# A change to a kernel

A Trainium2 kernel in raw Bass. Each change is traced through the code before it is run; then its result is given, and at the end why.

## The inputs

From the reference program:

~~~python
kernel_name = 'mk_conv_preact_d2_conv_nhwc256_9af07e'
~~~

The reference program's inputs, by name, type and shape:

~~~text
x: float32 [16, 112, 112, 256]
L0_conv_kernel: float32 [3, 3, 256, 1]
L1_conv_ca_w1: float32 [16, 256]
L1_conv_ca_w2: float32 [256, 16]
L1_conv_lsa_w: float32 [7, 7, 2, 1]
L1_conv_A: float32 [1, 16]
L1_conv_d_w: float32 [1, 1]
L1_conv_d_b: float32 [1]
L1_conv_B_w: float32 [16, 1]
L1_conv_B_b: float32 [16]
L1_conv_C_w: float32 [16, 1]
L1_conv_C_b: float32 [16]
L1_conv_bn_gamma: float32 [256]
L1_conv_bn_beta: float32 [256]
~~~

## The kernel

This version passes the check below. Parts that the changes do not touch are left out, as marked.

~~~python
import concourse.bass as bass
from concourse import mybir
from contextlib import ExitStack
def binary_conv_then_gated_ssm_block(
    nc: bass.Bass,
    x_d: bass.AP,
    conv_k_d: bass.AP,
    w1_d: bass.AP,
    w2_d: bass.AP,
    lsa_d: bass.AP,
    A_d: bass.AP,
    d_w_d: bass.AP,
# ... lines 13 to 20 left out
):
# ... lines 22 to 27 left out
    P = 128
    NB, H, W, C = x_d.shape
    HW = H * W
    NJ = C // P
    GS = C // 32
    RS = 16
    NS = H // RS
    SP = RS * W
    NT = SP // P
    TG = NT // 2
    TP = TG * P
    RT = TP // W
    HB = RT // 2 * W
    NTILE = NS * NJ * 2
# ... lines 42 to 55 left out
    assert HB * 2 == TP and NT % 2 == 0 and NB % GI == 0
    x1_d = nc.dram_tensor("x1_scratch", (NB, NJ, P, HW), fp32, kind="Internal").ap()
    feat_d = nc.dram_tensor("feat_scratch", (2, NB, HW), fp32, kind="Internal").ap()
# ... lines 59 to 62 left out
    with ctx:
        def sb(name, shape, dt=fp32):
            return ctx.enter_context(nc.sbuf_tensor(name, shape, dt))
        def pb(name, shape, dt=fp32):
            return ctx.enter_context(nc.psum_tensor(name, shape, dt))
        def sem(name):
            return ctx.enter_context(nc.semaphore(name))
        xt = sb("xt", [P, NJ, HW])
        stage = sb("stage", [P, 4 * SP])
        xin = [stage[:, b * SP:(b + 1) * SP].rearrange("p (t c) -> p t c", c=C) for b in range(3)]
        xm = [stage[:, 3 * SP + b * TP:3 * SP + (b + 1) * TP] for b in range(2)]
# ... lines 74 to 81 left out
        SQ = TP // 4
        srow = [hsum[:, SP // 2 + b * 2 * SQ:SP // 2 + (b + 1) * 2 * SQ].rearrange("p (a n) -> p a n", a=2)
                for b in range(2)]
        scratch = sb("scratch", [P, 4 * TP], fp16)
        packed, low_p = ([scratch[:, (2 * k + b) * TP:(2 * k + b + 1) * TP] for b in range(2)] for k in range(2))
# ... lines 87 to 89 left out
        kval = sb("kval", [P, NJ, 9])
        ident = sb("ident", [P, P])
        groups = sb("groups", [P, P])
        over_c = sb("over_c", [P, 32])
        lowsum_p = sb("lowsum_p", [P, NJ, NS])
        ones3 = sb("ones3", [3, P], bf16)
        w1 = sb("w1", [P, NJ, NRED])
        w2 = sb("w2", [NRED, C])
        xsum_p = sb("xsum_p", [P, NJ, 2 * NS])
        x1max_p = sb("x1max_p", [P, NJ, 2 * NS])
        x1sq_p = sb("x1sq_p", [P, NJ, NS])
        xsum = sb("xsum", [P, NJ])
        mean0 = sb("mean0", [P, NJ])
        nmean0 = sb("nmean0", [P, NJ])
        st = sb("st", [P, 16, NJ])
        fc_in = sb("fc_in", [P, NJ, 2])
        hid2 = sb("hid2", [NRED, 2])
        hid = sb("hid", [NRED, 1])
        cur = sb("cur", [P, 2, NJ])
# ... lines 109 to 115 stand in the diff
        bank = [psum[:, b * 1024:(b + 1) * 1024] for b in range(4)]
        turn = bank[0:2]
        tile_ps = bank[2]
        max_ps = [bank[3][:, 0:512], bank[3][:, 512:1024]]
        grp_ps = tile_ps[:, 1008:1008 + NJ]
        st_ps = tile_ps[:, 1000:1000 + 2 * NJ]
        hid_ps = tile_ps[0:NRED, 960:962]
        gate_ps = tile_ps[:, 980:980 + NJ]
        x_strips = x_d.rearrange("b h w c -> b (h w) c")
        out_strips = out_d.rearrange("b h w c -> b (h w) c")
        def strip(t, j, s):
            return t[:, j, s * SP:(s + 1) * SP]
        NU = H2 // RT
        assert NU == NS and NTILE == 4 * NU and NU >= 4
        def unit_px(u, part):
            p0 = part * H2 * W + u * TP
            return p0, p0 + TP
        def unit_part(j, u, part):
            p0, p1 = unit_px(u, part)
            return xt[:, j, p0:p1]
        def unit(j, u):
            return xt[:, j, :].rearrange("p (a n) -> p a n", a=2)[:, :, u * TP:(u + 1) * TP]
# ... lines 138 to 151 left out
        dcol = sb("dcol", [P, 2])
        states = sb("states", [P, GI])
        lsa = sb("lsa", [H, KS * KS * 2])
        shifts = sb("shifts", [H, H + KS - 1])
        params_in = sem("params_in")
        lsa_in = sem("lsa_in")
        p2_params = sem("p2_params")
        consts_made = sem("consts_made")
        taps_made = sem("taps_made")
        x_in = [sem(f"x_in{b}") for b in range(3)]
        turned = sem("turned")
        evacuated = sem("evacuated")
        xsum_made = sem("xsum_made")
        grp_made = sem("grp_made")
        mean_steps = sem("mean_steps")
        sign_steps = sem("sign_steps")
        signs_made = sem("signs_made")
        unpack_in = sem("unpack_in")
        unpack_steps = sem("unpack_steps")
# ... lines 171 to 177 stand in the diff
        var_made = sem("var_made")
        ln_made = sem("ln_made")
        rstd_made = sem("rstd_made")
        fc_in_made = sem("fc_in_made")
        hid_made = sem("hid_made")
        hid_in = sem("hid_in")
        gate_made = sem("gate_made")
        gexp_in = sem("gexp_in")
        gexp_made = sem("gexp_made")
        gate_in = sem("gate_in")
        g_in = [sem(f"g_in{b}") for b in range(4)]
        gated = sem("gated")
        maxed = sem("maxed")
        sum_out = [sem(f"sum_out{b}") for b in range(2)]
        max_turned = sem("max_turned")
# ... lines 193 to 198 stand in the diff
        ST_STEPS = ST1 + ST2 + ST3 + ST5 + ST6
        NP = 2 * NU
# ... lines 201 to 206 stand in the diff
            return (n + ring - 1 - b) // ring
        with nc.Block() as block:
            @block.sync
            def _(sp):
                def load_x(i, p):
                    p0, p1 = unit_px(p // 2, p % 2)
                    sp.dma_start(xin[p % 3], x_strips[i, p0:p1, :].rearrange("(p t) c -> p t c", t=TG)
                                 ).then_inc(x_in[p % 3], 16)
                def load_next_x(i, p):
                    sp.wait_ge(turned, i * NTILE + 2 * (p - 3) + 2)
                    load_x(i, p)
                def load_g(i, c):
                    sp.dma_start(xg[c % 4], x1_d[i, :, :, c * TP:(c + 1) * TP].rearrange("j c n -> c j n")
                                 ).then_inc(g_in[c % 4], 16)
                def load_next_g(i, c):
# ... lines 222 to 241 stand in the diff
                    load_x(0, p)
                for p in range(3, NP):
                    load_next_x(0, p)
                for src, col in ((A_d[0, :], 0), (B_w_d[:, 0], 1), (B_b_d, 2), (C_w_d[:, 0], 3), (C_b_d, 4)):
                    for i in range(GI):
                        sp.dma_start(scol[i * NST:(i + 1) * NST, col:col + 1],
                                     src.rearrange("(n o) -> n o", o=1)).then_inc(p2_params, 16)
                for src, col in ((d_w_d[0, :], 0), (d_b_d, 1)):
                    sp.dma_start(dcol[:, col:col + 1],
                                 src.rearrange("(n o) -> n o", o=1).broadcast_to([P, 1])).then_inc(p2_params, 16)
                sp.dma_start(lsa[:, :], lsa_d.broadcast_to([H, KS * KS * 2])).then_inc(lsa_in, 16)
                def image(i):
                    more, channels = i + 1 < NB, i >= 1
                    if more:
                        sp.wait_ge(turned, i * NTILE + NTILE)
# ... lines 257 to 294 stand in the diff
            @block.gpsimd
            def _(pool):
                steps = Steps(pool, consts_made, 0)
                steps(nc.gpsimd.memset(ident[:, :], 0.0))
                steps(nc.gpsimd.affine_select(out=ident[:, :], in_=ident[:, :], compare_op=ALU.not_equal, fill=1.0,
                                              base=0, pattern=[[-1, P]], channel_multiplier=1))
                steps(nc.gpsimd.memset(groups[:, :], 1.0))
                view = groups[:, :].rearrange("p (g c) -> p g c", c=GS)
                steps(nc.gpsimd.affine_select(out=view, in_=view, compare_op=ALU.is_ge, fill=0.0,
                                              base=0, pattern=[[-GS, P // GS], [0, GS]], channel_multiplier=1))
                steps(nc.gpsimd.affine_select(out=view, in_=view, compare_op=ALU.is_ge, fill=0.0,
                                              base=GS - 1, pattern=[[GS, P // GS], [0, GS]], channel_multiplier=-1))
                steps(nc.gpsimd.memset(ones3[:, :], 1.0))
                steps(nc.gpsimd.memset(signs_raw[:, :], HALF))
                steps(nc.gpsimd.memset(over_c[:, :], 1.0 / C))
            @block.scalar
            def _(act):
                nc.scalar.preload_act_table_set("natural_log_exp_and_others")
# ... lines 313 to 322 stand in the diff
                    nc.scalar.activation(dst, src, ACT.Identity,
                                         accum_out=xsum_p[:, j, 2 * u + part:2 * u + part + 1]).then_inc(evacuated, 1)
                def pack(i, k, first):
                    u, j = divmod(k, NJ)
                    act.wait_ge(convolved, i * (NU * NJ) + k + 1)
                    if not (first and k < 2):
                        act.wait_ge(added, i * NTILE + 2 * k - 2)
                    nc.scalar.activation(packed[k % 2].rearrange("p (b n) -> p b n", b=2),
# ... lines 331 to 337 stand in the diff
                                         ACT.Square, bias=nmean0[:, j:j + 1],
                                         accum_out=x1sq_p[:, j, u:u + 1]).then_inc(squared, 1)
                def inverse_deviation(i):
                    act.wait_ge(var_made, i + 1)
                    nc.scalar.activation(st[:, 6, :], st[:, 5, :], ACT.Ln).then_inc(ln_made, 1)
                    act.wait_ge(ln_made, i + 1)
                    nc.scalar.activation(st[:, 7, :], st[:, 6, :], ACT.Exp, scale=-0.5).then_inc(rstd_made, 1)
                def hidden(i):
                    act.wait_ge(hid_made, i + 1)
                    nc.scalar.activation(hid2[:, :], hid_ps, ACT.Relu, accum_out=hid[:, 0:1]).then_inc(hid_in, 1)
                def gate_exp(i):
                    act.wait_ge(gexp_in, i + 1)
                    nc.scalar.activation(st[:, 12, :], st[:, 11, :], ACT.Exp).then_inc(gexp_made, 1)
                def apply_gate(i, c, resident=False):
                    b = c % 4
                    if c == 0:
                        act.wait_ge(gate_in, i + 1)
                    if resident and c >= 4:
                        act.wait_ge(maxed, i * NP + c - 3)
                        act.wait_ge(summed, i * NP + c - 3)
                    if not resident:
                        act.wait_ge(g_in[b], i * (16 * turns(b, 4, NP)) + 16 * (c // 4 + 1))
                    for j in range(NJ):
                        src = xt[:, j, c * TP:(c + 1) * TP] if resident else xg[b][:, j, :]
# ... lines 362 to 367 stand in the diff
                    if c % 2 == 0:
                        act.wait_ge(sum_out[b], i * (16 * turns(b, 2, NS)) + 16 * (s // 2) + 1)
                    nc.scalar.activation(srow[b][:, c % 2, :], sum_ps(c), ACT.Identity).then_inc(averaged, 1)
                for n in range(NTILE):
                    evacuate(0, n, False)
                def image(i):
                    first, more, channels = i == 0, i + 1 < NB, i >= 1
                    for h in range(NP):
                        u, j = divmod(h, NJ)
                        if h >= 4 and more:
                            evacuate(i + 1, 2 * (h - 4), True)
                        pack(i, h, first)
                        if h >= 5 and channels:
# ... lines 381 to 388 stand in the diff
                            square(i, u - 1, j, first)
                        if h == 1 and channels:
                            gate_exp(i - 1)
                        if h >= 3 and channels:
                            apply_gate(i - 1, h - 3)
                    def evacuate_next(n):
                        if more:
                            evacuate(i + 1, 4 * (NU - 2) + n, True)
                    evacuate_next(0)
                    evacuate_next(1)
                    if channels:
                        average(i - 1, 9)
                    evacuate_next(2)
# ... lines 402 to 421 stand in the diff
                    apply_gate(NB - 1, c, True)
# ... lines 423 to 428 stand in the diff
                dve.wait_ge(consts_made, 8)
                steps = Steps(dve, taps_made, 0)
                steps(nc.vector.tensor_scalar(kval[:, :, :], kraw[:, :, :], 0.0, 4.0, ALU.is_ge, ALU.mult))
                steps(nc.vector.tensor_scalar(kval[:, :, :], kval[:, :, :], -2.0, None, ALU.add))
                steps(nc.vector.tensor_reduce(border[:, :], kval[:, :, :], AX, ALU.add))
                steps(nc.vector.tensor_scalar(border[:, :], border[:, :], -HALF, None, ALU.mult))
                for j in range(NJ):
                    for t in range(9):
                        steps(nc.vector.tensor_scalar(taps[:, j, t, :], ident[:, :], kval[:, j, t:t + 1], None, ALU.mult))
                def sums_of_x(i):
                    dve.wait_ge(evacuated, i * NTILE + NTILE)
                    nc.vector.tensor_reduce(xsum[:, :], xsum_p[:, :, :], AX, ALU.add).then_inc(xsum_made, 1)
                def mean_of_x(i):
                    steps = Steps(dve, mean_steps, i * 2)
                    dve.wait_ge(grp_made, i + 1)
                    steps(nc.vector.tensor_scalar(mean0[:, :], grp_ps, 1.0 / (GS * HW), None, ALU.mult))
                    steps(nc.vector.tensor_scalar(nmean0[:, :], mean0[:, :], -1.0, None, ALU.mult))
                def compare(dst, rows_of, j, op1, v):
                    r0, r1 = rows_of
                    return nc.vector.tensor_scalar(dst, xt[:, j, r0 * W:r1 * W].rearrange("p (h w) -> p h w", w=W),
                                                   mean0[:, j:j + 1], v, ALU.is_ge, op1)
                def make_signs(i, u, j):
# ... lines 451 to 463 left out
                    nc.vector.scalar_tensor_tensor(
                        rows, xt[:, j, r0 * W:(r0 + RT) * W].rearrange("p (h w) -> p h w", w=W),
                        mean0[:, j:j + 1], rows, ALU.is_ge, ALU.add).then_inc(signs_made, 1)
                def add_convolution(i, u, j):
                    k = 2 * u + j
                    b = k % 2
                    base = i * (3 * NU * NJ) + 3 * k
                    dve.wait_ge(unpack_in, i * (NU * NJ) + k + 1)
                    nc.vector.tensor_scalar(low_p[b], packed[b], ROUND, ROUND, ALU.add, ALU.subtract
                                            ).then_inc(unpack_steps, 1)
                    dve.wait_ge(unpack_steps, base + 1)
                    nc.vector.tensor_tensor(packed[b], packed[b], low_p[b], ALU.subtract).then_inc(unpack_steps, 1)
                    nc.vector.tensor_scalar(low_p[b], low_p[b], 1.0 / PACK, 0.0, ALU.mult, ALU.add,
                                            accum_out=lowsum_p[:, j, u:u + 1]).then_inc(unpack_steps, 1)
                    for part, conv in enumerate((packed[b], low_p[b])):
                        hold(dve, unpack_steps, base + 2 + part)
                        px = unit_part(j, u, part)
                        nc.vector.tensor_tensor_reduce(
                            out=px, in0=conv, in1=px, scale=1.0, scalar=-3.0e38, op0=ALU.add, op1=ALU.max,
                            accum_out=x1max_p[:, j, 2 * u + part:2 * u + part + 1]).then_inc(added, 1)
                m1, e2, d, var, rs, t, xmean = (st[:, k, :] for k in (2, 3, 4, 5, 7, 8, 10))
                def image_sums(i):
                    steps = Steps(dve, st_steps, i * ST_STEPS)
                    dve.wait_ge(added, i * NTILE + NTILE)
                    steps(nc.vector.tensor_reduce(st[:, 9, :], x1max_p[:, :, :], AX, ALU.max))
                    steps(nc.vector.tensor_reduce(t, packsum_p[:, :, :], AX, ALU.add))
                    steps(nc.vector.tensor_tensor(t, t, xsum[:, :], ALU.add))
                    dve.wait_ge(unpack_steps, i * (3 * NU * NJ) + 3 * NU * NJ)
# ... lines 492 to 497 stand in the diff
                    assert steps.n == ST1
                def image_variance(i):
                    steps = Steps(dve, st_steps, i * ST_STEPS + ST1)
                    dve.wait_ge(st_made, i + 1)
                    steps(nc.vector.tensor_scalar(m1, st_ps[:, 0:NJ], 1.0 / (GS * HW), None, ALU.mult))
                    steps(nc.vector.tensor_scalar(e2, st_ps[:, NJ:2 * NJ], 1.0 / (GS * HW), None, ALU.mult))
                    steps(nc.vector.tensor_tensor(d, m1, xmean, ALU.subtract))
                    steps(nc.vector.tensor_tensor(d, d, d, ALU.mult))
                    steps(nc.vector.tensor_tensor(var, e2, d, ALU.subtract))
                    steps(nc.vector.tensor_scalar(var, var, 0.0, EPS, ALU.max, ALU.add))
                    dve.sem_inc(var_made, 1)
                    assert steps.n == ST2
                def attention_inputs(i):
                    steps = Steps(dve, st_steps, i * ST_STEPS + ST1 + ST2)
                    dve.wait_ge(rstd_made, i + 1)
                    steps(nc.vector.tensor_tensor(t, var, rs, ALU.mult))
                    steps(nc.vector.tensor_tensor(t, t, rs, ALU.mult))
                    steps(nc.vector.tensor_scalar(t, t, -0.5, 1.5, ALU.mult, ALU.add))
# ... lines 516 to 526 left out
                    dve.sem_inc(gexp_in, 1)
                    assert steps.n == ST5
                def image_gate(i):
                    steps = Steps(dve, st_steps, i * ST_STEPS + ST1 + ST2 + ST3 + ST5)
                    dve.wait_ge(gexp_made, i + 1)
                    steps(nc.vector.tensor_scalar(st[:, 13, :], st[:, 12, :], 1.0, None, ALU.add))
                    steps(nc.vector.reciprocal(st[:, 14, :], st[:, 13, :]))
                    steps(nc.vector.tensor_tensor(cur[:, 1, :], rs, st[:, 14, :], ALU.mult))
                    steps(nc.vector.tensor_scalar(cur[:, 0, :], m1, -1.0, None, ALU.mult))
                    steps(nc.vector.tensor_copy(par[:, bass.ds(i, 1), :],
                                                cur[:, :, :].rearrange("p (o a) j -> p o (a j)", o=1)))
                    steps(nc.vector.tensor_tensor(gbias[:, :], cur[:, 0, :], cur[:, 1, :], ALU.mult))
                    dve.sem_inc(gate_in, 1)
                    assert steps.n == ST6
                def max_halves(i, c):
                    dve.wait_ge(gated, i * NP + c + 1)
                    if c >= 2:
                        dve.wait_ge(max_turned, i * NRED_STEPS + 2 * (c - 1))
                    nc.vector.tensor_tensor(xm[c % 2], xg[c % 4][:, 0, :], xg[c % 4][:, 1, :], ALU.max
# ... lines 546 to 565 stand in the diff
                        u, j = divmod(h, NJ)
                        if u + 2 < NU:
                            make_signs(i, u + 2, j)
                        if h >= 4 and channels:
# ... lines 570 to 575 stand in the diff
                        if h == 1 and channels:
                            image_gate(i - 1)
# ... lines 578 to 584 stand in the diff
                        mean_of_x(i + 1)
                        for h in range(4):
# ... lines 587 to 600 stand in the diff
                for c in range(NP):
                    if c + 1 < NP:
                        max_halves(NB - 1, c + 1)
                    reduce_blocks(NB - 1, c)
            @block.tensor
# ... lines 606 to 612 stand in the diff
                    if n > 4 * (NU - 2):
                        pe.wait_ge(evacuated, i * NTILE + n - 1)
                    elif not first:
                        pe.wait_ge(evacuated, i * NTILE + n)
                    for t in range(TG):
                        ins = nc.tensor.transpose(turned_ps(n)[:, t * P:(t + 1) * P],
                                                  xin[b][:, t, j * P:(j + 1) * P], ident[:, :])
                    ins.then_inc(turned, 1)
                def group_sums(i):
                    pe.wait_ge(xsum_made, i + 1)
                    nc.tensor.matmul(grp_ps, groups[:, :], xsum[:, :], start=True, stop=True).then_inc(grp_made, 1)
                def stat_sums(i, more):
                    pe.wait_ge(sums_made, i + 1)
                    if more:
                        pe.wait_ge(xsum_made, i + 2)
                    nc.tensor.matmul(st_ps, groups[:, :], st[:, 0:2, :].rearrange("p a j -> p (a j)"),
                                     start=True, stop=True).then_inc(st_made, 1)
                def hidden(i):
                    pe.wait_ge(fc_in_made, i + 1)
                    for j in range(NJ):
                        ins = nc.tensor.matmul(hid_ps, w1[:, j, :], fc_in[:, j, :], start=j == 0, stop=j == NJ - 1)
                    ins.then_inc(hid_made, 1)
                def gate(i):
                    pe.wait_ge(hid_in, i + 1)
                    for j in range(NJ):
                        ins = nc.tensor.matmul(gate_ps[:, j:j + 1], w2[:, j * P:(j + 1) * P], hid[:, :],
                                               start=True, stop=True)
                    ins.then_inc(gate_made, 1)
                def channel_sums(i, c):
                    pe.wait_ge(gated, i * NP + c + 1)
                    for j in range(NJ):
                        for q in range(4):
                            ins = nc.tensor.matmul(sum_ps(c)[32 * q:32 * (q + 1), :], over_c[:, :],
                                                   xg[c % 4][:, j, q * SQ:(q + 1) * SQ],
                                                   start=j == 0, stop=j == NJ - 1)
# ... lines 648 to 665 stand in the diff
                    blocks_back(i, c)
                def image(i):
                    first, more, channels = i == 0, i + 1 < NB, i >= 1
                    for h in range(NP):
                        u, j = divmod(h, NJ)
                        n = 2 * (h - 4)
                        pe.wait_ge(signs_made, i * NP + 2 * min(u + 1, NU - 1) + j + 1)
                        if not (first and h < 2):
                            pe.wait_ge(unpack_in, i * NP + h - 1)
                        if h == 0 and i >= 2:
                            pe.wait_ge(averaged, (i - 2) * NP + 11)
                        if h == 4 and i >= 2:
                            pe.wait_ge(averaged, (i - 2) * NP + NP)
                        if h >= 6 and channels:
                            pe.wait_ge(averaged, (i - 1) * NP + h - 5)
                        for t in range(9):
                            if t == 5 and h >= 4 and more:
                                turn_tile(i + 1, n)
                            dh, dw = divmod(t, 3)
                            for b in range(2):
                                r = u * RT + b * (RT // 2) + dh
                                moving = signs[:, j, r:r + RT // 2, dw:dw + W]
                                ins = nc.tensor.matmul(turn[h % 2][:, b * 512:b * 512 + HB], taps[:, j, t, :],
                                                       moving, start=t == 0, stop=t == 8)
# ... lines 690 to 696 stand in the diff
                            if channels:
# ... lines 698 to 703 stand in the diff
                            blocks_back(i - 1, h - 5)
                        if h >= 4 and more:
                            turn_tile(i + 1, n + 1)
                    def turn_next(n):
                        if more:
                            turn_tile(i + 1, 4 * (NU - 2) + n)
                    if channels or more:
                        turn_next(0)
                        pe.wait_ge(unpack_in, i * NP + NP)
                        turn_next(1)
                    if channels:
                        channels_late(i - 1, 9)
                    turn_next(2)
                    turn_next(3)
                    if channels:
                        channels_late(i - 1, 10)
                    for n in range(4, 8):
                        turn_next(n)
# ... lines 722 to 739 stand in the diff
        NQ = NB * NPQ
        assert NQ <= SP and NB * W <= SP
        pix = [piece(k, NQ) for k in range(5)]
        scan_in = [[piece(3 * b + k, TC) for k in range(3)] for b in range(2)]
        decay, bm, hs = ([piece(k + b, TC) for b in range(2)] for k in (6, 8, 10))
        cm = [stage[:, 3 * SP:4 * SP], hsum]
        yrow = [piece(12, TC, GI), piece(13, TC, GI)]
        carry = sb("carry", [P, 1])
        bands = stage[0:H, 0:KS * 2 * H].rearrange(
            "p (d k h) -> p d k h", d=KS, k=2)
        WQ = W + KS - 1
        fpad = [xc[k][0:H, :, :].rearrange("p j n -> p (j n)")[:, 0:NB * WQ].rearrange("p (b w) -> p b w", w=WQ)
                for k in range(2)]
        s_out, y_in = (signs_raw[0:H, 2 * k * SP:2 * (k + 1) * SP].bitcast(fp32)[:, 0:NB * W] for k in range(2))
        assert NB * WQ <= NJ * SP
        split = stage[0:H, SP:3 * SP].bitcast(bf16)[:, 0:3 * NB * W].rearrange(
            "p (k n) -> p k n", k=3)
        p2_consts = sem("p2_consts")
        feat_in = sem("feat_in")
# ... lines 759 to 785 left out
        with nc.Block() as block:
            def store_y(sp, n):
                g, c = divmod(n, NCH)
                sp.wait_ge(y_evac, n + 1)
                sp.dma_start(y_d[g * GI:(g + 1) * GI, c * TC:(c + 1) * TC], yrow[n % 2]).then_inc(y_out[n % 2], 16)
            def evac_y(act, n):
# ... lines 792 to 794 left out
                nc.scalar.activation(yrow[n % 2].rearrange("p (b n) -> p b n", b=4),
                                     y_ps, ACT.Identity).then_inc(y_evac, 1)
            @block.sync
            def _(sp):
                sp.dma_start(pix[0].rearrange("p (b q) -> p b q", b=NB),
                             feat_d[0, :, :].rearrange("b (p q) -> p b q", p=P)).then_inc(feat_in, 16)
                sp.wait_ge(pads_made, 2)
                for k in range(2):
                    sp.dma_start(fpad[k][:, :, PAD:PAD + W],
                                 feat_d[k, :, :].rearrange("b (h w) -> h b w", w=W)).then_inc(conv_in, 16)
# ... lines 805 to 809 left out
                for g in range(NGRP):
                    for c in range(NCH):
# ... lines 812 to 815 left out
                        for k, src in ((0, feat_d[0]), (1, ssm_d[0]), (2, ssm_d[1])):
# ... lines 817 to 832 left out
            def _(pool):
# ... lines 834 to 854 left out
            def _(act):
# ... lines 856 to 881 left out
            def _(dve):
# ... lines 883 to 904 left out
                for dh in range(KS):
                    for m in range(2 * KS):
                        dw, k = divmod(m, 2)
# ... lines 908 to 942 left out
            def _(pe):
# ... lines 944 to 971 left out
        def load_slot(sp, arrived, i, s):
            sp.dma_start(slots[s], x1_d[i, :, :, s * SP:(s + 1) * SP].rearrange("j c n -> c j n")
# ... lines 974 to 1000 left out
        with nc.Block() as block:
            @block.sync
            def _(sp):
# ... lines 1004 to 1015 left out
            def _(pe):
# ... lines 1017 to 1022 left out
            def _(act):
# ... lines 1024 to 1036 left out
            def _(dve):
                dve.sem_inc(u_made3, U3)
                with dve.Fori(0, NIT) as it:
                    for n in range(NN):
                        h, s = divmod(n, NS)
# ... lines 1042 to 1101 left out
        with nc.Block() as block:
            @block.sync
            def _(sp):
                for s in range(NS):
                    sp.sem_inc(arrived4[s], 32)
                def step(it, more):
                    for n in range(NN):
                        h, s = divmod(n, NS)
                        sp.wait_ge(staged, it * (NN * TG) + (n + 1) * TG + E4)
# ... lines 1111 to 1122 left out
            def _(pe):
                def spread(it, n, first=False):
                    pe.wait_ge(arrived4[n % NS], it * 64 + 32 * (n // NS + 1))
                    if not first:
# ... lines 1127 to 1130 left out
                def step(it, more):
                    for n in range(NN):
# ... lines 1133 to 1135 left out
                        for k in range(TG):
                            if k != 3:
                                pe.wait_ge(staged, it * (NN * TG) + n * TG + (k if k > 3 else k + 1))
                            for v in range(2):
                                for j in range(NJ):
                                    block_in = slots[n % NS][:, j, :].rearrange("c (p t) -> c t p", t=NT)[:, 2 * k + v, :]
                                    last = nc.tensor.transpose(
                                        out_ps[k % 4][:, v * C + j * P:v * C + (j + 1) * P], block_in, ident[:, :])
# ... lines 1144 to 1150 left out
            def _(act):
# ... lines 1152 to 1162 left out
                def step(it, more):
                    for n in range(NN):
# ... lines 1165 to 1167 left out
                        for k in range(TG):
                            act.wait_ge(turned4, it * (NN * TG) + n * TG + k + 1)
                            nc.scalar.activation(outs[n % 2][:, 2 * k:2 * k + 2, :].rearrange("p t c -> p (t c)"),
                                                 out_ps[k % 4], ACT.Identity).then_inc(staged, 1)
# ... lines 1172 to 1177 left out
            def _(dve):
                def make_u(it, n, first=False):
# ... lines 1180 to 1185 left out
                    if not first:
# ... lines 1187 to 1238 left out
~~~

## The check

Each version is built for the chip and then run in the instruction-level simulator with its race detector on. The run must end, and the outputs must be finite and agree with the reference within bounds. A version can fail by a data race, a semaphore race, a deadlock, NaN or inf, wrong values, a read of memory that it has not written, or a refusal by the build. The simulator fills memory that was never written with NaN and refuses most reads of bytes that still belong to an earlier tile. The race detector takes semaphore waits and drains, with what follows from them, as order. Queue order serves between TensorE's matmuls and transposes, except in the row-tile case below; on another engine it does not order a compute instruction's write after an earlier compute instruction's read, whatever the distance. It also counts as data races, when nothing orders them, two engines on one PSUM bank and 32-partition quadrant, reads included; two matmuls from different row tiles of one tiling mode into one bank and quadrant; and two Pool instructions in which different Q7 cores both read or both write the same 16 partitions, the cores being counted from each operand's start partition. A wait on an engine's compute instruction covers its earlier compute instructions. Most reads of SBUF or PSUM bytes last written under another tensor's name are refused, padding included.

## Change 1, to the kernel above

~~~diff
--- before.py
+++ after.py
@@ -109,7 +109,8 @@
         gbias = sb("gbias", [P, NJ])
         par = sb("par", [P, NB, 2 * NJ])
         bnsum = sb("bnsum", [P, NB, 2 * NJ])
-        pmax = sb("pmax", [P, 2 * NS, TG])
+        pmax = sb("pmax", [P, 2 * NS * TG])
+        pmax_rows = sb("pmax_rows", [2 * NS * TG, P])
         gammas = sb("gammas", [P, NJ])
         betas = sb("betas", [P, NJ])
         psum = pb("psum", [P, 8 * 512])
@@ -171,7 +172,7 @@
         convolved = sem("convolved")
         added = sem("added")
         squared = sem("squared")
-        stored = [sem(f"stored{u}") for u in range(NU)]
+        stored = [[sem(f"stored{u}_{j}") for j in range(NJ)] for u in range(NU)]
         sums_made = sem("sums_made")
         st_made = sem("st_made")
         st_steps = sem("st_steps")
@@ -193,6 +194,8 @@
         reduced = sem("reduced")
         summed = sem("summed")
         averaged = sem("averaged")
+        rows_turned = sem("rows_turned")
+        rows_made = sem("rows_made")
         feats_out = sem("feats_out")
         SIGN_STEPS = 2 * NJ + NJ * NU
         ST1, ST2, ST3, ST5, ST6 = 7, 6, 8, 1, 6
@@ -201,6 +204,10 @@
         NRED_STEPS = 2 * NP
         def sum_ps(c):
             return (tile_ps if c >= 11 else turn[0 if c >= 9 else c % 2])[:, 0:SQ]
+        def tile(n):
+            u, part, j = n // 4, n // 2 % 2, n % 2
+            return (u, j, part) if u == NU - 1 else (u, part, j)
+        rows_ps = max_ps[1][0:2 * NS * TG, 384:384 + P]
         def turned_ps(n):
             return turn[1] if n >= 4 * (NU - 2) and n % 2 else tile_ps
         def turns(b, ring, n):
@@ -222,20 +229,18 @@
                     sp.wait_ge(maxed, i * NP + c - 3)
                     sp.wait_ge(summed, i * NP + c - 3)
                     load_g(i, c)
-                def store(i, u):
-                    sp.wait_ge(added, i * NTILE + 4 * (u + 1))
-                    for part in range(2):
-                        p0, p1 = unit_px(u, part)
-                        sp.dma_start(x1_d[i, :, :, p0:p1].rearrange("j c n -> c j n"),
-                                     xt[:, :, p0:p1]).then_inc(stored[u], 16)
+                def store(i, u, j):
+                    sp.wait_ge(added, i * NTILE + 4 * u + 2 * j + 2)
+                    sp.dma_start(x1_d[i, j, :, :].rearrange("c (a n) -> c a n", a=2)[:, :, u * TP:(u + 1) * TP],
+                                 unit(j, u)).then_inc(stored[u][j], 16)
                 def sums_out(i, s):
                     sp.wait_ge(averaged, i * NP + 2 * s + 2)
                     sp.dma_start(feat_d[0, i, s * SP:(s + 1) * SP].rearrange("(a q n) -> q a n", a=2, q=4),
                                  srow[s % 2][0:P:32, :, :]).then_inc(sum_out[s % 2], 16)
                 def max_out(i):
-                    sp.wait_ge(reduced, i * NRED_STEPS + NRED_STEPS)
-                    sp.dma_start(feat_d[1, i, :].rearrange("(s p t) -> p s t", s=2 * NS, p=P),
-                                 pmax[:, :, :]).then_inc(feats_out, 16)
+                    sp.wait_ge(rows_made, i + 1)
+                    sp.dma_start(feat_d[1, i, :].rearrange("(b p) -> b p", p=P), pmax_rows[:, :]
+                                 ).then_inc(feats_out, 16)
                 for dst, src in ((kraw, conv_k_d), (w1, w1_d), (w2, w2_d), (gammas, gamma_d), (betas, beta_d)):
                     sp.dma_start(dst[:], src).then_inc(params_in, 16)
                 for p in range(3):
@@ -257,38 +262,45 @@
                         for p in range(3):
                             load_x(i + 1, p)
                     if i >= 2:
+                        sums_out(i - 2, NS - 2)
                         sums_out(i - 2, NS - 1)
-                        max_out(i - 2)
                     if channels:
                         for u in range(NU):
-                            sp.wait_ge(stored[u], i * 32)
+                            for j in range(NJ):
+                                sp.wait_ge(stored[u][j], i * 16)
+                        if i >= 2:
+                            sp.wait_ge(maxed, (i - 1) * NP)
+                            sp.wait_ge(summed, (i - 1) * NP)
                         for c in range(4):
                             load_g(i - 1, c)
                     for h in range(NP):
-                        if h >= 2 and h % 2 == 0:
-                            store(i, h // 2 - 1)
+                        if h >= 1:
+                            store(i, (h - 1) // 2, (h - 1) % 2)
                         if h >= 4 and more:
                             load_next_x(i + 1, h - 1)
                         if h >= 5 and channels:
                             load_next_g(i - 1, h - 1)
+                        if h == 4 and i >= 2:
+                            max_out(i - 2)
                         if h >= 6 and h % 2 == 0 and channels:
                             sums_out(i - 1, (h - 6) // 2)
                     if more:
                         load_next_x(i + 1, NP - 1)
-                    store(i, NU - 1)
+                    store(i, NU - 1, NJ - 1)
                     if channels:
                         load_next_g(i - 1, NP - 1)
                         sums_out(i - 1, 4)
-                        sums_out(i - 1, 5)
                 for i in range(NB):
                     image(i)
+                sums_out(NB - 2, NS - 2)
                 sums_out(NB - 2, NS - 1)
                 max_out(NB - 2)
                 for s in range(NS):
                     sums_out(NB - 1, s)
                 max_out(NB - 1)
                 for u in range(NU):
-                    sp.wait_ge(stored[u], 32 * NB)
+                    for j in range(NJ):
+                        sp.wait_ge(stored[u][j], 16 * NB)
                 sp.wait_ge(feats_out, 16 * NB + 1)
                 for b in range(2):
                     sp.wait_ge(sum_out[b], NB * 16 * turns(b, 2, NS) + 1)
@@ -313,10 +325,10 @@
                 for b in range(2):
                     act.sem_inc(sum_out[b], 1)
                 def evacuate(i, n, reuse):
-                    u, part, j = n // 4, n // 2 % 2, n % 2
-                    if reuse and n % 4 == 0:
-                        act.wait_ge(stored[u], i * 32)
-                        act.wait_ge(squared, i * (NU * NJ) - NU * NJ + NJ * (u + 1))
+                    u, part, j = tile(n)
+                    if reuse:
+                        act.wait_ge(stored[u][j], i * 16)
+                        act.wait_ge(squared, (i - 1) * NP + NJ * u + j + 1)
                     act.wait_ge(turned, i * NTILE + n + 1)
                     dst = unit_part(j, u, part).rearrange("c (p t) -> c p t", t=TG)
                     src = turned_ps(n)[:, 0:TP].rearrange("c (t p) -> c p t", t=TG)
@@ -331,7 +343,7 @@
                                          banks(turn[k % 2], HB), ACT.Identity, bias=border[:, j:j + 1],
                                          accum_out=packsum_p[:, j, u:u + 1]).then_inc(unpack_in, 1)
                 def square(i, u, j, first):
-                    act.wait_ge(added, i * NTILE + 4 * (u + 1))
+                    act.wait_ge(added, i * NTILE + 4 * u + 2 * j + 2)
                     if not (first and u == 0 and j == 0):
                         act.wait_ge(squared, i * (NU * NJ) + u * NJ + j)
                     nc.scalar.activation(squares.rearrange("p (a n) -> p a n", a=2), unit(j, u),
@@ -362,6 +374,10 @@
                         ins = nc.scalar.activation(xg[b][:, j, :], src, ACT.Identity, bias=gbias[:, j:j + 1],
                                                    scale=cur[:, 1, j:j + 1])
                     ins.then_inc(gated, 1)
+                def max_rows(i):
+                    act.wait_ge(rows_turned, i + 1)
+                    act.wait_ge(feats_out, i * 16 + 1)
+                    nc.scalar.activation(pmax_rows[:, :], rows_ps, ACT.Identity).then_inc(rows_made, 1)
                 def average(i, c):
                     s, b = c // 2, c // 2 % 2
                     act.wait_ge(summed, i * NP + c + 1)
@@ -381,8 +397,13 @@
                             average(i - 1, h - 5)
                         if h >= 4 and more:
                             evacuate(i + 1, 2 * (h - 4) + 1, True)
-                        if h < 2 and i >= 2:
-                            average(i - 2, NP - 2 + h)
+                        if h == 0 and i >= 2:
+                            average(i - 2, 11)
+                            average(i - 2, 12)
+                        if h == 1 and i >= 2:
+                            average(i - 2, 13)
+                        if h == 3 and i >= 2:
+                            max_rows(i - 2)
                         if h == 0 and channels:
                             hidden(i - 1)
                         if u >= 1:
@@ -402,20 +423,23 @@
                     evacuate_next(3)
                     if channels:
                         average(i - 1, 10)
-                    for j in range(NJ):
-                        square(i, NU - 1, j, first)
-                    for n in range(4, 8):
-                        evacuate_next(n)
+                    square(i, NU - 1, 0, first)
+                    evacuate_next(4)
+                    evacuate_next(5)
+                    square(i, NU - 1, 1, first)
+                    evacuate_next(6)
+                    evacuate_next(7)
                     if channels:
                         apply_gate(i - 1, 11)
-                        average(i - 1, 11)
                         apply_gate(i - 1, 12)
                         apply_gate(i - 1, 13)
                     inverse_deviation(i)
                 for i in range(NB):
                     image(i)
-                average(NB - 2, NP - 2)
-                average(NB - 2, NP - 1)
+                average(NB - 2, 11)
+                average(NB - 2, 12)
+                average(NB - 2, 13)
+                max_rows(NB - 2)
                 hidden(NB - 1)
                 gate_exp(NB - 1)
                 for c in range(NP):
@@ -423,6 +447,7 @@
                     if c >= 1:
                         average(NB - 1, c - 1)
                 average(NB - 1, NP - 1)
+                max_rows(NB - 1)
             @block.vector
             def _(dve):
                 dve.wait_ge(params_in, 80)
@@ -492,6 +517,8 @@
                     steps(nc.vector.tensor_reduce(st[:, 15, :], lowsum_p[:, :, :], AX, ALU.add))
                     steps(nc.vector.scalar_tensor_tensor(st[:, 0, :], st[:, 15, :], 1.0 - PACK, t, ALU.mult, ALU.add))
                     steps(nc.vector.tensor_copy(xmean, mean0[:, :]))
+                    if i >= 1:
+                        reduce_blocks(i - 1, 10)
                     dve.wait_ge(squared, i * (NS * NJ) + NS * NJ)
                     steps(nc.vector.tensor_reduce(st[:, 1, :], x1sq_p[:, :, :], AX, ALU.add))
                     dve.sem_inc(sums_made, 1)
@@ -546,20 +573,18 @@
                                             ).then_inc(maxed, 1)
                 def reduce_blocks(i, c):
                     if c == 0:
-                        dve.wait_ge(feats_out, i * 16 + 1)
+                        if i >= 1:
+                            dve.wait_ge(rows_turned, i)
                     for q in range(2):
                         t0, t1 = 4 * q, min(4 * q + 4, TG)
                         dve.wait_ge(max_turned, i * NRED_STEPS + 2 * c + q + 1)
-                        nc.vector.tensor_reduce(pmax[:, c, t0:t1],
+                        nc.vector.tensor_reduce(pmax[:, c * TG + t0:c * TG + t1],
                                                 max_ps[q][:, 0:(t1 - t0) * P].rearrange("p (t c) -> p t c", c=P),
                                                 AX, ALU.max).then_inc(reduced, 1)
                 sums_of_x(0)
                 mean_of_x(0)
                 for h in range(4):
                     make_signs(0, h // 2, h % 2)
-                def channels_last(i, c):
-                    max_halves(i, c)
-                    reduce_blocks(i, c)
                 def image(i):
                     more, channels = i + 1 < NB, i >= 1
                     for h in range(NP):
@@ -570,6 +595,8 @@
                             max_halves(i - 1, h - 4)
                         if h >= 5 and channels:
                             reduce_blocks(i - 1, h - 5)
+                        if h == 1 and i >= 2:
+                            reduce_blocks(i - 2, 13)
                         add_convolution(i, u, j)
                         if h == 0 and channels:
                             gate_argument(i - 1)
@@ -578,7 +605,6 @@
                     if channels:
                         max_halves(i - 1, 10)
                         reduce_blocks(i - 1, 9)
-                        reduce_blocks(i - 1, 10)
                     image_sums(i)
                     if more:
                         sums_of_x(i + 1)
@@ -587,14 +613,17 @@
                             make_signs(i + 1, h // 2, h % 2)
                     image_variance(i)
                     if channels:
-                        channels_last(i - 1, 11)
+                        max_halves(i - 1, 11)
+                        max_halves(i - 1, 12)
                     attention_inputs(i)
                     if channels:
-                        channels_last(i - 1, 12)
-                        channels_last(i - 1, 13)
+                        reduce_blocks(i - 1, 11)
+                        reduce_blocks(i - 1, 12)
+                        max_halves(i - 1, 13)
                 dve.sem_inc(feats_out, 1)
                 for i in range(NB):
                     image(i)
+                reduce_blocks(NB - 2, 13)
                 gate_argument(NB - 1)
                 image_gate(NB - 1)
                 max_halves(NB - 1, 0)
@@ -606,7 +635,8 @@
             def _(pe):
                 pe.wait_ge(consts_made, 8)
                 def turn_tile(i, n, first=False):
-                    p, j = divmod(n, 2)
+                    u, part, j = tile(n)
+                    p = 2 * u + part
                     b = p % 3
                     if j == 0:
                         pe.wait_ge(x_in[b], i * (16 * turns(b, 3, NP)) + 16 * (p // 3 + 1))
@@ -648,18 +678,23 @@
                     ins.then_inc(summed, 1)
                 def blocks_back(i, c):
                     pe.wait_ge(maxed, i * NP + c + 1)
+                    if c == 0 and i >= 1:
+                        pe.wait_ge(rows_made, i)
                     for q in range(2):
                         if c >= 1:
                             pe.wait_ge(reduced, i * NRED_STEPS + 2 * c + q - 1)
                         for t in range(4 * q, min(4 * q + 4, TG)):
                             ins = nc.tensor.transpose(max_ps[q][:, (t - 4 * q) * P:(t - 4 * q + 1) * P],
-                                                      xm[c % 2].rearrange("c (p t) -> c t p", t=TG)[:, t, :],
+                                                      xm[c % 2][:, t * P:(t + 1) * P],
                                                       ident[:, :])
                         ins.then_inc(max_turned, 1)
                 for n in range(NTILE):
                     turn_tile(0, n, n == 0)
                 group_sums(0)
                 pe.wait_ge(taps_made, 4 + 9 * NJ)
+                def max_rows(i):
+                    pe.wait_ge(reduced, i * NRED_STEPS + NRED_STEPS)
+                    nc.tensor.transpose(rows_ps, pmax[:, :], ident[:, :]).then_inc(rows_turned, 1)
                 def channels_late(i, c):
                     pe.wait_ge(averaged, i * NP + c)
                     channel_sums(i, c)
@@ -690,7 +725,8 @@
                         ins.then_inc(convolved, 1)
                         if h == 0:
                             if i >= 2:
-                                channels_late(i - 2, NP - 2)
+                                channels_late(i - 2, 11)
+                                channels_late(i - 2, 12)
                             if channels:
                                 hidden(i - 1)
                         if h == 1:
@@ -698,6 +734,8 @@
                                 gate(i - 1)
                             if i >= 2:
                                 channels_late(i - 2, NP - 1)
+                        if h == 3 and i >= 2:
+                            max_rows(i - 2)
                         if h >= 5 and channels:
                             pe.wait_ge(unpack_in, i * NP + h)
                             channel_sums(i - 1, h - 5)
@@ -722,18 +760,18 @@
                     stat_sums(i, more)
                     if more:
                         group_sums(i + 1)
-                    if channels:
-                        channels_late(i - 1, 11)
                 for i in range(NB):
                     image(i)
-                channels_late(NB - 2, NP - 2)
-                channels_late(NB - 2, NP - 1)
+                for c in range(11, NP):
+                    channels_late(NB - 2, c)
+                max_rows(NB - 2)
                 hidden(NB - 1)
                 gate(NB - 1)
                 for c in range(NP):
                     pe.wait_ge(averaged, (NB - 1) * NP + (c if c >= 9 else c - 1))
                     channel_sums(NB - 1, c)
                     blocks_back(NB - 1, c)
+                max_rows(NB - 1)
         flat = xt[:, :, :].rearrange("p j n -> p (j n)")
         def piece(k, n=SP, parts=P):
             return flat[0:parts, k * SP:k * SP + n]
~~~

### Trace

1. The hunks in order.
- `pmax` becomes [P, 2*NS*TG]; `pmax_rows` is new SBUF.
- `stored` is split per (u, j). New semaphores are `rows_turned` and `rows_made`.
- `tile(n)` reorders the last unit's tiles. `rows_ps` is columns 384:512 of `max_ps[1]`.
- SP: `store` per (u, j); `max_out` from `pmax_rows`; extra `maxed`/`summed` waits; `sums_out(5)` moves to the next image.
- ACT: `evacuate` and `square` waits, new `max_rows`, averages 11 to 13 moved.
- DVE: `reduce_blocks` 10 to 13 moved, and the `feats_out` wait becomes `rows_turned`.
- PE: `turn_tile` uses `tile`, `blocks_back` reads contiguous columns, `max_rows` is new, late channels 11 and 12 move to h == 0.

2. Sizes. The literal 13 beside `NP - 1` gives NP = 14, NU = NS = 7, H = 112. HW/(14*128) gives TG = 7 with W = 112, so TP = 896, NTILE = 28, SQ = 224. `pmax` is 98 columns and `pmax_rows` is [98, 128], growing SBUF by 512 bytes per partition. `max_ps[1]` uses 3*128 = 384 columns, so `rows_ps` takes the last 128 of that same bank.

3. Does the max layout keep pixel order? `xm[c % 2][:, t * P:(t + 1) * P]` is pixels c*896 + t*128 + p. The reduction writes `pmax[p, c*7+t]`; the transpose gives row c*7+t, column p. `"(b p) -> b p"` places it at (c*7+t)*128 + p, the same pixel. All 98 columns are written over c = 0..13 and t = 0..6. Input [128, 98], identity [128, 128] and output [98, 128] agree.

4. `tile(n)`: n = 24..27 gives (part, j) = (0,0), (1,0), (0,1), (1,1). For n = 25, p = 13 and j = 0, so `x_in` is waited there; n = 26 reuses p = 12, still resident since the next image's loads wait for all 28 turns. `load_next_x` for p = 13 waits 22, which covers tiles 20 and 21 of p = 10. `evacuate` uses the same map.

5. Is `evacuate` safe against store and square? `store(i,u,j)` waits 4u+2j+2; `added` rises twice per k = 2u+j, so that is exact. Its AP [P, 2, TP] matches `unit(j,u)`. `evacuate(i+1,n)` waits `stored[u][j] >= (i+1)*16` and `squared >= i*14 + 2u + j + 1`. At h = 4, squares (0,0) and (0,1) were issued at h = 2 and 3. At h = 13, n = 18 and 19 need u = 4, issued by h = 11. At the end, `square(6,0)` precedes n = 24, 25 and `square(6,1)` precedes n = 26, 27. ACT never waits on its own later work.

6. Can SP stall before the stores that ACT needs? At h, SP issues store index h-1, while ACT's evacuation needs index h-3 at most. `store(6,0)` comes at SP's h = 13. `store(6,1)` follows `load_next_x(13)`, which needs 22 turns; tile 21 needs tile 19 evacuated and, by `pe.wait_ge(unpack_in, i * NP + NP)`, the `pack` of h = 13, which waits for no store. No cycle.

7. Late channels of image i-2 during image i.
- End of image i-1 on DVE: `max_halves` 11 and 12, attention, then `reduce_blocks` 11 waits for `max_turned` 23, made by PE at image i, h = 0.
- PE reaches that with signs up to 4 already made by `make_signs(i+1, ...)`, before the stall.
- PE c = 11: `averaged` 11 was set by ACT at the end of image i-1; `reduced` 21 and 22 come from `reduce_blocks(i - 1, 10)` in `image_sums`.
- PE c = 12: `averaged` 12 is ACT's h = 0 `average(11)`, after `pack(0)`, whose convolution precedes it on PE. `maxed` 13 was made before the stall with `max_turned` 22. `reduced` 23 and 24 come from DVE as it unblocks.
- `max_halves(13)` needs `max_turned` 24 and `gated` 14, both reachable.
- PE h = 1: conv, `gate`, c = 13. DVE's `gate_argument` at h = 0 waits for `gate`, which needs only h = 1's convolution. `reduce_blocks(13)` then meets 27 and 28. This chain closes.

8. Does `reduce_blocks(i-1,10)` inside `image_sums` block ACT's squares? All adds precede it. PE's c = 10 needs `averaged` 10 and `reduced` 19 and 20, from `average(9)` and `reduce_blocks(9)`, both earlier. It is not wrapped in `steps`, so `ST1` stays 7.

9. SP at the start of image i >= 2 waits `averaged` 14 and `summed` 14 of image i-2, made by ACT and PE at h = 1. Nothing in h = 0, 1 needs a store or `load_g` of image i, since `apply_gate` starts at h = 3. The new waits on `maxed` and `summed` at (i-1)*14 cover all readers of the four `xg` slots.

10. PSUM. `sum_ps(11..13)` is the first bank of `tile_ps`. Tile 26's read is over because `gated` 12 comes after its evacuation on ACT. Each later c waits for `averaged` c; `turn_tile(i+1,0)` at h = 4 comes after `averaged` 14. The small results at columns 960 and up lie in the second bank.

11. The shared bank of `rows_ps`. PE's `max_rows` waits for `reduced` 28, so DVE is finished with both `max_ps` banks. ACT reads after `rows_turned`. PE's next write, `blocks_back(i-1,0)`, waits `rows_made >= i-1`, counting images 0..i-2. The PSUM page of the Trainium skill makes same-bank access by two engines an error, and these waits separate all three engines. The c = 0 transposes lack a `reduced` wait, but `max_rows` on PE already took it.

12. `pmax` rewrite: `rows_turned >= i` before c = 0 is exact. `pmax_rows` rewrite: `feats_out >= i*16+1` means DVE's +1 and i whole DMAs; the next DMA is issued only after `rows_made`, so no partial count can meet it. `xm` slots 0 and 1 are free for c = 0, 1 since DVE waited 26 and 28. `srow`: c = 12 waits for s = 0, 2, 4 out, with s = 4 issued at the previous image's end; s = 5 waits `averaged` 12.

13. Tail. PE runs c = 11..13 and `max_rows(NB-2)`; ACT averages the same, DVE reduces 13, SP sends s = 5, 6 and `max_out(NB-2)` before the last image's outputs. `max_rows(NB-1)` on ACT waits for that DMA, and SP then waits 16*NB+1. Resident gating waits `gate_in`, which follows all of these.

14. No fault was found. The riskiest access is ACT's read of `rows_ps` beside `max_ps[1]`, closed by `pe.wait_ge(rows_made, i)`. The remaining doubt is the unseen lines. The forecast is a pass.

Verdict before the run: it passes the check (chance of passing: 82 in 100).

### Result

The version passed the check. It also gave the right result on a Trainium2 chip.

## Why change 1 passed

A near version failed with a data race:

~~~text
RaceCondition: Single-core race (core 0)
WRITE(xc0) without proper synchronization with prior op READ(xc0) which is DVE instruction #398, but this WRITE is only synchronized with DVE instructions through #395. The current op is SDMA packets on HWDGE queue of SP (qSPDynamicHW) engines 0,1,2,3,4,5,6,7,8,9,10,11,12,13,14,15 (#143 on engine 0).
Prior Instruction I-7195 : DVE TensorTensor wait:S[max_turned]>=24 out=[dt.float32@stage_set+6272:[[7168, 128], [1, 896]]] in=[dt.float32@xc0_set+1792:[[3584, 128], [1, 896]], dt.float32@xc0_set+2688:[[3584, 128], [1, 896]]] op=AluOpType.max  update:S[maxed]++1
[cut]
~~~

From that version to this one:

~~~diff
--- before.py
+++ after.py
@@ -269,4 +269,7 @@
                             for j in range(NJ):
                                 sp.wait_ge(stored[u][j], i * 16)
+                        if i >= 2:
+                            sp.wait_ge(maxed, (i - 1) * NP)
+                            sp.wait_ge(summed, (i - 1) * NP)
                         for c in range(4):
                             load_g(i - 1, c)
~~~

The riskiest place is the reload of the `xg` slots at the start of image i >= 2. There SP issues `load_g(i - 1, c)` for c = 0..3, while the last readers from image i-2 are PE's `channel_sums` and DVE's `max_halves`.

`sums_out(i-2, NS-1)` waits for `averaged`. This covers `summed`, since `average` waits for it, but not `maxed`: `channels_late` runs `channel_sums` before `blocks_back` waits for `maxed`. `sp.wait_ge(maxed, (i - 1) * NP)` closes that.

The near version differs only by lacking the `maxed` and `summed` waits. The message names DVE's TensorTensor with `max_turned>=24`, output at `stage_set+6272` and input at `xc0_set+1792`. That is `max_halves(0, 13)`: 2*(13-1) = 24, `xm[1]`, slot 13 % 4 = 1. The write is therefore very likely `load_g(1, 1)` at image 2, ordered only through DVE #395 while the read is #398.

In the kernel before the change, `max_out(i - 2)` stood before these loads and waited for all 28 of `reduced`, which follow `max_halves` on DVE. `max_out` now comes at h == 4.

The deciding rule comes from the message: a DMA write needs a wait that covers the earlier DVE read. This version also gave the right result on the chip; the near version's chip behaviour is not run.

The trace in hindsight. The forecast was right. Step 9 decided it: "cover all readers of the four `xg` slots" is the fact the near run confirms, though step 14 named `rows_ps` as riskiest.

Step 1 is false where it has averages 12 and 13 and late channel 12 move: before the change `average(i - 2, NP - 2 + h)` already made 12 at h == 0 and 13 at h == 1, and `channels_late(i - 2, NP - 2)` already ran 12 at h == 0. Only 11 moves there.

Step 7 is false where `gate` "needs only h = 1's convolution": `gate` also has `pe.wait_ge(hid_in, i + 1)`, so it needs ACT's `hidden`, behind `average(i - 2, 12)` and thus PE's channel 12. The chain still closes. That step also leans on `gate_argument`, whose opening lines are left out.

Step 13 is false in "which follows all of these": no wait ties `gate_in` to SP's sends of s = 5, 6; `sum_out` guards `srow`.

The pass settles step 14's doubt about unseen lines for the checked runs.

To carry over. When a DMA send that carried a wait is moved later, list every reader that wait had covered and check each remaining wait before the buffer's reload; a semaphore for one reader (`averaged`) need not cover the other (`maxed`).
